# A change to a kernel

A Trainium2 kernel in Tile for eight cores. Each change is traced through the code before it is run; then its result is given, and at the end why.

## The kernel

This version passes the check below.

~~~python
from concourse import mybir
import concourse.bass as bass
from concourse.libnrt import ArmIdentity, get_dma_mask_from_physical, logical_to_physical_core_id
AF = mybir.ActivationFunctionType
ALU = mybir.AluOpType
AX = mybir.AxisListType
ET = mybir.EngineType
BF = mybir.dt.bfloat16
HF = mybir.dt.float16
F32 = mybir.dt.float32
ALL = [list(range(8))]
def input_shard_spec():
    spec = {"L0_attn_x": (("core_a", "core_b"), "hbm", None)}
    every = ("core_a", "core_b", "hbm")
    for n in ("ln_g", "ln_b", "b1", "bg", "b2"):
        spec["L0_ffn_e_" + n] = (every, None)
    for n in ("W1", "Wg", "W2"):
        spec["L0_ffn_e_" + n] = (every, None, None)
    return spec
def kernel(tc, ins, outs):
    nc = tc.nc
    with tc.sbuf_pool(name="sb", bufs=1) as sb, tc.psum_pool(name="ps", bufs=1) as pp:
        with nc.allow_low_precision(reason="half-precision matmul operands; sums stay in fp32"):
            with tc.manual_schedule(engines={ET.PE, ET.Activation, ET.DVE}):
                body(tc, ins, outs, sb, pp)
def body(tc, ins, outs, sb, pp):
    nc = tc.nc
    V, S, P, T = nc.vector, nc.scalar, nc.gpsimd, nc.tensor
    A = {k[len("L0_attn_"):]: v for k, v in ins.items() if k.startswith("L0_attn_")}
    M = {k[len("L0_ffn_"):]: v for k, v in ins.items() if k.startswith("L0_ffn_")}
    out = outs[0]
    def st(shape, dt, name):
        return sb.tile(shape, dt, name=name, tag=name)
    def pt(name, bank, dt=F32):
        return pp.tile([128, 512 if dt == F32 else 1024], dt, name=name, tag=f"bank{bank}")
    def bc(ap, axis, n):
        ap = ap.unsqueeze(axis)
        shape = list(ap.shape)
        shape[axis] = n
        return ap.broadcast_to(shape)
    fl2 = lambda ap: ap.rearrange("p a b -> p (a b)")
    fl3 = lambda ap: ap.rearrange("p a b c -> p (a b c)")
    ld = nc.sync.dma_start
    r128 = lambda a: a.rearrange("(r c) -> r c", c=128)
    kpf = lambda a: a.rearrange("(k p) f -> p k f", p=128)
    xt = st([128, 4, 256], BF, "xt")
    xsrc = A["x"][0].rearrange("(t p) d -> p t d", p=128)
    rows1 = st([18, 128], BF, "rows1")
    rowa = st([4, 128], BF, "rowa")
    wq = st([128, 2, 512], BF, "wq")
    wk = st([128, 2, 512], BF, "wk")
    wv = st([128, 2, 512], BF, "wv")
    wo = st([128, 4, 256], BF, "wo")
    for g in range(2):
        ld(out=xt[:, 2 * g:2 * g + 2, :], in_=xsrc[:, 2 * g:2 * g + 2, :])
    S.dma_start(out=wq[:], in_=kpf(A["Wq"][:, :]))
    S.preload_act_table_set("natural_log_exp_and_others")
    ld(out=rowa[:], in_=r128(A["alpha"][:, :].flatten()))
    ld(out=wk[:], in_=kpf(A["Wk"][:, :]))
    ld(out=rows1[0:4, :], in_=r128(A["bq"][:]))
    ld(out=rows1[4:8, :], in_=r128(A["bk"][:]))
    ld(out=rows1[8:12, :], in_=r128(A["bv"][:]))
    ld(out=rows1[12:16, :], in_=r128(A["aug_param"][:, :, :].flatten()))
    ld(out=rows1[16:18, :], in_=r128(A["ln_bias"][:]))
    ld(out=wo[:], in_=kpf(A["Wo"][:, :]))
    ld(out=wv[:], in_=kpf(A["Wv"][:, :]))
    gb = st([128, 256], BF, "gb")
    lnb = st([128, 256], BF, "lnb")
    bo1 = st([1, 256], BF, "bo1")
    ld(out=gb[:], in_=A["ln_scale"][:].partition_broadcast(128))
    ld(out=lnb[:], in_=A["ln_bias"][:].partition_broadcast(128))
    ld(out=bo1[:], in_=A["bo"][:].unsqueeze(0))
    sq = st([16, 256], BF, "sq")
    ld(out=sq[:], in_=M["slot_query"][0, :, :])
    W = {}
    def ldw(n):
        W[n] = st([128, 2, 256], BF, n)
        ld(out=W[n][:], in_=kpf(M[n][:, :]))
    rows2 = st([16, 128], BF, "rows2")
    for i, n in enumerate(("d_bq", "c_bq", "d_bv", "c_bv")):
        ld(out=rows2[2 * i:2 * i + 2, :], in_=r128(M[n][:]))
    for n in ("d_Wq", "d_Wk"):
        ldw(n)
    ld(out=rows2[8:12, :], in_=M["e_ln_g"][:, :].rearrange("e (r c) -> (e r) c", c=128))
    ld(out=rows2[12:16, :], in_=M["e_ln_b"][:, :].rearrange("e (r c) -> (e r) c", c=128))
    pid = nc.sync.partition_id()
    for n in ("d_Wv", "c_Wq", "c_Wo"):
        ldw(n)
    eb1 = st([1, 2, 2, 8, 128], BF, "eb1")
    ld(out=eb1[:, 0], in_=M["e_b1"][:, :].rearrange("e (f c) -> e f c", c=128).unsqueeze(0))
    ld(out=eb1[:, 1], in_=M["e_bg"][:, :].rearrange("e (f c) -> e f c", c=128).unsqueeze(0))
    def sel(t, pattern, op, base, cm):
        P.affine_select(out=t, in_=t, pattern=pattern, compare_op=op, fill=0.0, base=base, channel_multiplier=cm)
    zer = st([128, 512], HF, "zer")
    V.memset(zer[:], 0.0)
    ident = st([128, 128], HF, "ident")
    P.memset(ident[:], 1.0)
    sel(ident[:], [[-1, 128]], ALU.is_equal, 0, 1)
    eps5 = st([128, 1], F32, "eps5")
    P.memset(eps5[:], 1e-5)
    eps6 = st([128, 1], F32, "eps6")
    P.memset(eps6[:], 1e-6)
    identb = st([128, 128], BF, "identb")
    P.tensor_copy(out=identb[:], in_=ident[:])
    hm2 = st([128, 2], HF, "hm2")
    P.memset(hm2[:], 1.0)
    sel(hm2[:], [[-64, 2]], ALU.is_ge, 0, 1)
    sel(hm2[:], [[64, 2]], ALU.is_ge, 63, -1)
    ones = st([128, 128], HF, "ones")
    P.memset(ones[:], 1.0)
    hmask = st([128, 8], HF, "hmask")
    P.memset(hmask[:], 1.0)
    sel(hmask[:], [[-16, 8]], ALU.is_ge, 0, 1)
    sel(hmask[:], [[16, 8]], ALU.is_ge, 15, -1)
    ctab = st([128, 64], F32, "ctab")
    P.memset(ctab[:], 0.0)
    P.memset(ctab[:, 1:56:18], 1.0)
    ppid = nc.gpsimd.partition_id()
    cmask = st([128, 8], F32, "cmask")
    P.tensor_copy(out=cmask[:], in_=ctab[:, bass.ds(ppid * 8, 8)])
    ti = st([128, 512], F32, "ti")
    P.iota(ti[:], pattern=[[1, 512]], base=1, channel_multiplier=0, allow_small_or_imprecise_dtypes=True)
    hz = st([128, 2, 8, 4], HF, "hz")
    vt = st([128, 4, 2, 128], HF, "vt")
    selS = st([128, 16], HF, "selS")
    selSf = st([128, 16], F32, "selSf")
    iv = ident[0:16, 0:16].rearrange("p (b h q) -> p h b q", h=2, q=2)
    combo = st([16, 2, 4, 2, 2], HF, "combo")
    ndf = st([16, 4, 2, 2], F32, "ndf")
    hmaskf = st([128, 8], F32, "hmaskf")
    hmx = st([128, 8, 16], HF, "hmx")
    selq = st([3, 8, 2], HF, "selq")
    hx = st([16, 16, 16], HF, "hx")
    def dummies(n, bank, width=512):
        warm = pt("warm", bank)
        for _ in range(n):
            T.matmul(warm[:, 0:width], lhsT=zer[:, 0:128], rhs=zer[:, 0:width], start=True, stop=True)
    mv = st([128, 4, 2], F32, "mv")
    rs = st([128, 4], F32, "rs")
    b6 = [st([128, 6], F32, f"b6{t}") for t in range(4)]
    xn = st([128, 4, 256], HF, "xn")
    xT = st([128, 2, 512], HF, "xT")
    cpa = pt("cpa", 6, BF)
    cps = pt("cps", 4, BF)
    xpv = [pt(f"xps{g}", 5 + 2 * g, HF)[:, 0:512].rearrange("p (k f) -> p k f", k=2) for g in range(2)]
    cv = st([128, 16], F32, "cv")
    bq, bk, bv, au = (cv[:, 4 * i:4 * i + 4] for i in range(4))
    def rstd(dst, var, eps, scale=1.0):
        S.activation(out=dst, in_=var, func=AF.Ln, bias=eps[0:dst.shape[0]], scale=scale)
        S.activation(out=dst, in_=dst, func=AF.Exp, scale=-0.5)
    def xnorm(t):
        V.tensor_scalar(out=xn[:, t, :], in0=xt[:, t, :], scalar1=mv[:, t, 0:1], scalar2=rs[:, t:t + 1], op0=ALU.subtract, op1=ALU.mult)
    def xtrans(t):
        for k in range(2):
            T.transpose(xpv[t // 2][:, k, (t % 2) * 128:(t % 2) * 128 + 128], xn[:, t, k * 128:(k + 1) * 128], ident[:])
    nal = st([128, 4], F32, "nal")
    lnd = st([128, 4], F32, "lnd")
    dec = st([128, 4], F32, "dec")
    od2 = st([128, 4], F32, "od2")
    bvs = st([128, 4], F32, "bvs")
    hau = st([128, 4], F32, "hau")
    nld = st([128, 4], F32, "nld")
    dummies(8, 0)
    T.transpose(cpa[:, 0:4], rowa[:], identb[0:4, 0:4])
    dummies(2, 0)
    for t in (0, 1):
        V.bn_stats(out=b6[t][:], in_=xt[:, t, :])
    for t in (0, 1):
        V.bn_aggr(out=mv[:, t, :], in_=b6[t][:])
    rstd(rs[:, 0:2], mv[:, 0:2, 1], eps5)
    for t in (2, 3):
        V.bn_stats(out=b6[t][:], in_=xt[:, t, :])
    V.tensor_scalar(out=nal[:], in0=cpa[:, 0:4], scalar1=-1.0, scalar2=80.0, op0=ALU.mult, op1=ALU.min)
    for t in (2, 3):
        V.bn_aggr(out=mv[:, t, :], in_=b6[t][:])
    rstd(rs[:, 2:4], mv[:, 2:4, 1], eps5)
    S.activation(out=nal[:], in_=nal[:], func=AF.Exp)
    S.activation(out=lnd[:], in_=nal[:], func=AF.Ln, bias=1.0)
    P.tensor_scalar(out=nld[:], in0=lnd[:], scalar1=-1.0, scalar2=None, op0=ALU.mult)
    S.preload_act_table_set("exp_and_others")
    S.activation(out=dec[:], in_=lnd[:], func=AF.Exp, scale=-1.0)
    for t in (0, 1):
        xnorm(t)
        xtrans(t)
    dummies(2, 0, 256)
    for t in (2, 3):
        xnorm(t)
        xtrans(t)
    T.transpose(cps[:, 0:18], rows1[:], identb[0:18, 0:18])
    dummies(1, 0, 256)
    for g in range(2):
        V.tensor_copy(out=xT[:, :, g * 256:(g + 1) * 256], in_=xpv[g])
    V.tensor_copy(out=cv[:], in_=cps[:, 0:16])
    lbT = st([128, 2], HF, "lbT")
    V.tensor_copy(out=lbT[:], in_=cps[:, 16:18])
    P.tensor_scalar(out=hau[:], in0=au, scalar1=0.5, scalar2=None, op0=ALU.mult)
    P.tensor_scalar(out=od2[:], in0=dec[:], scalar1=-2.0, scalar2=2.0, op0=ALU.mult, op1=ALU.add)
    P.tensor_tensor(out=bvs[:], in0=od2[:], in1=bv, op=ALU.mult)
    wom = st([128, 4], F32, "wom")
    jh = st([128, 256], HF, "jh")
    junk = st([128, 512], F32, "junk")
    wop = st([128, 4, 258], HF, "wop")
    boc = st([1, 258], HF, "boc")
    gl = st([128, 256], HF, "gl")
    colf = st([128, 4], F32, "colf")
    lnbc = st([128, 256], HF, "lnbc")
    cz = st([128, 1], F32, "cz")
    vx1 = st([128, 4], F32, "vx1")
    s5 = st([128, 4], F32, "s5")
    rsi = st([128, 4], F32, "rsi")
    b6l = st([128, 6], F32, "b6l")
    lmv = st([128, 2], F32, "lmv")
    jh2 = st([128, 256], HF, "jh2")
    bom = st([1, 1], F32, "bom")
    lnm = st([128, 1], F32, "lnm")
    jhx = [jh, st([128, 256], HF, "jhb")]
    for c in range(4):
        V.tensor_scalar(out=jhx[c % 2][:], in0=wo[:, c, :], scalar1=-1.0 / 512, scalar2=None, op0=ALU.mult, op1=ALU.add, accum_out=wom[:, c:c + 1])
        P.tensor_scalar(out=wop[:, c, 0:256], in0=wo[:, c, :], scalar1=0.5, scalar2=wom[:, c:c + 1], op0=ALU.mult, op1=ALU.add)
    def pcenter(dst, src, m):
        V.tensor_scalar(out=jh[0:m.shape[0], :], in0=src, scalar1=-1.0 / 256, scalar2=None, op0=ALU.mult, op1=ALU.add, accum_out=m)
        P.tensor_scalar(out=dst, in0=src, scalar1=1.0, scalar2=m, op0=ALU.mult, op1=ALU.add)
    P.tensor_scalar(out=vx1[:], in0=mv[:, :, 1], scalar1=1.0, scalar2=1.0 + 1e-5, op0=ALU.mult, op1=ALU.add)
    colb = st([1, 1], F32, "colb")
    qs = st([128, 4, 512], HF, "qs")
    th = st([128, 4, 512], HF, "th")
    qk = st([128, 4, 512], HF, "qk")
    va = st([128, 4, 512], HF, "va")
    pwr = st([128, 4, 512], HF, "pwr")
    qpw = st([128, 4, 512], HF, "qpw")
    def power(c):
        S.activation(out=pwr[:, c, :], in_=ti[:], func=AF.Exp, scale=nld[:, c:c + 1])
    sc = pt("sc", 4)
    scv = sc[:, 0:32].rearrange("p (t h) -> p t h", h=8)
    def proj(w, c, name, bank):
        ps = pt(name, bank)
        for k in range(2):
            T.matmul(ps[:], lhsT=w[:, k, c * 128:(c + 1) * 128], rhs=xT[:, k, :], start=k == 0, stop=k == 1)
        return ps
    def scores(c):
        for t in range(4):
            T.matmul(scv[:, t, 2 * c:2 * c + 2], lhsT=qk[:, c, t * 128:(t + 1) * 128], rhs=hm2[:], start=True, stop=True)
    vps = {}
    def vevac(c):
        S.activation(out=va[:, c, :], in_=vps[c][:], func=AF.Identity, bias=bvs[:, c:c + 1], scale=od2[:, c:c + 1])
    def qkm(c):
        V.scalar_tensor_tensor(out=qk[:, c, :], in0=kps[c][:], scalar=bk[:, c:c + 1], in1=qs[:, c, :], op0=ALU.add, op1=ALU.mult)
    def qsv(c):
        S.activation(out=qs[:, c, :], in_=qps[c][:], func=AF.Identity, bias=bq[:, c:c + 1], scale=1.0)
    V.tensor_scalar(out=jh[:], in0=lnb[:], scalar1=-1.0 / 256, scalar2=None, op0=ALU.mult, op1=ALU.add, accum_out=lnm[:])
    P.tensor_scalar(out=lnbc[:], in0=lnb[:], scalar1=1.0, scalar2=lnm[:], op0=ALU.mult, op1=ALU.add)
    P.tensor_tensor(out=gl[:], in0=lnbc[:], in1=gb[:], op=ALU.mult)
    gw = st([128, 5, 256], HF, "gw")
    for i in range(4):
        gwl = P.tensor_tensor(out=gw[:, i, :], in0=wop[:, i, 0:256], in1=gl[:], op=ALU.mult)
    power(0)
    qps, kps = [], []
    for c in range(4):
        qps.append(proj(wq, c, f"q{c}", 2 * (c % 2)))
        kps.append(proj(wk, c, f"k{c}", 2 * (c % 2) + 1))
        if c >= 2:
            scores(c - 2)
        qsv(c)
        qkm(c)
    def wacc(i):
        n = 128 if i < 4 else 1
        V.tensor_scalar(out=jhx[i % 2][0:n, :], in0=gw[0:n, i, :], scalar1=1.0 / 128, scalar2=None, op0=ALU.mult, op1=ALU.add, accum_out=(colf[:, i:i + 1] if i < 4 else colb[:]))
    tanh = lambda c: S.activation(out=th[:, c, :], in_=qs[:, c, :], func=AF.Tanh, scale=hau[:, c:c + 1])
    smx = st([128, 4], F32, "smx")
    sme = st([128, 4, 8], F32, "sme")
    sms = st([128, 4], F32, "sms")
    attn = st([128, 4, 8], HF, "attn")
    u = st([128, 4, 512], HF, "u")
    asb = st([128, 4, 512], HF, "asb")
    stt = st([128, 4, 512], HF, "stt")
    prod = st([128, 4, 512], HF, "prod")
    carry = st([128, 4], F32, "carry")
    crow = [st([128, 8, 2], F32, f"crow{g}") for g in range(2)]
    crx = [st([128, 8, 2], F32, f"crx{g}") for g in range(2)]
    aps = {}
    def abro(c, bank):
        aps[c] = pt(f"a{c}", bank)
        for t in range(4):
            for j in range(2):
                T.matmul(aps[c][j * 64:j * 64 + 64, t * 128:(t + 1) * 128], lhsT=attn[:, t, 2 * c + j:2 * c + j + 1].broadcast_to([128, 64]),
                         rhs=ident[:], start=True, stop=True)
    def acopy(c):
        S.copy(out=asb[:, c, :], in_=aps[c][:])
    def center(dst, src, parts, name):
        s = st([parts, 1], F32, name + "cs")
        S.activation(out=junk[0:parts, 0:256], in_=src, func=AF.Identity, scale=-1.0 / 256, accum_out=s[:])
        S.activation(out=dst, in_=src, func=AF.Identity, bias=s[:])
    def umul(c):
        if c == 0:
            return V.tensor_tensor(out=u[:, c, :], in0=va[:, c, :], in1=aps[c][:], op=ALU.mult)
        return P.tensor_tensor(out=u[:, c, :], in0=va[:, c, :], in1=asb[:, c, :], op=ALU.mult)
    def scan(c):
        V.tensor_tensor_scan(out=stt[:, c, :], data0=dec[:, c:c + 1].broadcast_to([128, 512]), data1=u[:, c, :],
                             initial=0.0, op0=ALU.mult, op1=ALU.add)
    def gate(c, E):
        return E.tensor_tensor(out=prod[:, c, :], in0=stt[:, c, :], in1=qs[:, c, :], op=ALU.mult)
    def qpower(c):
        V.tensor_tensor(out=qpw[:, c, :], in0=qs[:, c, :], in1=pwr[:, c, :], op=ALU.mult)
    def state(g):
        V.tensor_tensor(out=crow[g][:], in0=bc(stt[:, 2 * g:2 * g + 2, 511], 1, 8), in1=bc(cmask[:], 2, 2), op=ALU.mult)
        with tc.collective(replica_groups=ALL, shared_outs=[crx[g][:]], sems=1, stream=f"s1{g}") as cc:
            inc = cc.remote_dma_broadcast_einops(crx[g][:], crow[g][:], remote_sem=cc.sems[0], rearrange="R p S f -> S p R f")
            cc.wait_inc(cc.sems[0], inc, acquire=[crx[g][:]])
    wopc = st([128, 4, 258], HF, "wopc")
    def carried(g):
        V.tensor_reduce(out=carry[:, 2 * g:2 * g + 2], in_=crx[g][:].rearrange("p r c -> p c r"), axis=AX.X, op=ALU.add)
        for c in (2 * g, 2 * g + 1):
            V.tensor_scalar(out=wopc[:, c, 0:257], in0=wop[:, c, 0:257], scalar1=carry[:, c:c + 1], scalar2=None, op0=ALU.mult)
    wps = []
    def wtile(g):
        wps.append(pt(f"w{g}", (1, 2, 0, 3)[g]))
    def wmm(lhs, rhs, first=False, last=False):
        for t in range(4):
            T.matmul(wps[t][:, 0:257], lhsT=lhs[:, t * 128:(t + 1) * 128], rhs=rhs[:, 0:257], start=first, stop=last)
    vps[0] = proj(wv, 0, "v0", 5)
    scores(2)
    tanh(0)
    vevac(0)
    dummies(1, 7)
    scores(3)
    vps[1] = proj(wv, 1, "v1", 6)
    V.tensor_scalar(out=jhx[1][0:1, :], in0=bo1[:], scalar1=-1.0 / 256, scalar2=None, op0=ALU.mult, op1=ALU.add, accum_out=bom[:])
    V.tensor_reduce(out=smx[:], in_=scv, axis=AX.X, op=ALU.max)
    V.tensor_tensor(out=sme[:], in0=scv, in1=bc(smx[:], 2, 8), op=ALU.subtract)
    S.activation(out=sme[:], in_=sme[:], func=AF.Exp, scale=0.125)
    V.bn_stats(out=b6l[:], in_=lnb[:])
    V.tensor_reduce(out=sms[:], in_=sme[:], axis=AX.X, op=ALU.add)
    V.reciprocal(out=sms[:], in_=sms[:])
    V.tensor_tensor(out=attn[:], in0=sme[:], in1=bc(sms[:], 2, 8), op=ALU.mult)
    dummies(2, 7)
    abro(0, 0)
    abro(1, 2)
    vps[2] = proj(wv, 2, "v2", 7)
    abro(2, 3)
    vps[3] = proj(wv, 3, "v3", 1)
    abro(3, 4)
    vevac(1)
    for c in range(1, 4):
        acopy(c)
        if c < 3:
            vevac(c + 1)
    wacc(0)
    wacc(1)
    umul(0)
    V.bn_aggr(out=lmv[:], in_=b6l[:])
    scan(0)
    with tc.issue_after(gwl.ins):
        umul(1)
        umul(2)
        u3 = umul(3)
    wacc(2)
    wacc(3)
    V.tensor_copy(out=wop[:, :, 256], in_=colf[:])
    scan(1)
    state(0)
    with tc.issue_after(u3.ins):
        P.tensor_scalar(out=boc[:, 0:256], in0=bo1[:], scalar1=1.0, scalar2=bom[:], op0=ALU.mult, op1=ALU.add)
        P.tensor_tensor(out=gw[0:1, 4, :], in0=boc[:, 0:256], in1=gl[0:1, :], op=ALU.mult)
        P.tensor_scalar(out=cz[:], in0=lmv[:, 1:2], scalar1=1.0, scalar2=1e-5, op0=ALU.mult, op1=ALU.add)
    scan(2)
    scan(3)
    state(1)
    with tc.issue_after(u3.ins):
        gate(0, P)
        g1last = gate(1, P)
    for c in range(1, 4):
        power(c)
    for c in range(1, 4):
        tanh(c)
    wacc(4)
    V.tensor_copy(out=boc[:, 256:257], in_=colb[:])
    carried(0)
    qpower(0)
    qpower(1)
    gate(2, V)
    gate(3, V)
    qpower(2)
    qpower(3)
    carried(1)
    worow = st([1, 258], HF, "worow")
    rps = pt("rps", 7)
    dummies(10, 5)
    for c in range(4):
        T.matmul(rps[0:1, 0:257], lhsT=ones[:, 0:1], rhs=wop[:, c, 0:257], start=c == 0, stop=False)
    for t in range(4):
        wtile(t)
    wmm(th[:, 0], wop[:, 0], first=True)
    dummies(4, 5)
    wmm(th[:, 1], wop[:, 1])
    dummies(2, 5)
    wmm(th[:, 2], wop[:, 2])
    T.matmul(rps[0:1, 0:257], lhsT=ones[0:1, 0:1], rhs=boc[:, 0:257], start=False, stop=True)
    S.copy(out=worow[:, 0:257], in_=rps[0:1, 0:257])
    S.preload_act_table_set("natural_log_exp_and_others")
    wmm(th[:, 3], wop[:, 3])
    for t in range(4):
        T.matmul(wps[t][:, 0:257], lhsT=ones[0:1, :], rhs=worow[:, 0:257], start=False, stop=False)
    for c in range(2):
        wmm(qpw[:, c], wopc[:, c])
    for c in (0, 2, 3, 1):
        wmm(prod[:, c], wop[:, c])
    wmm(qpw[:, 2], wopc[:, 2])
    wmm(qpw[:, 3], wopc[:, 3], last=True)
    c2p = pt("c2p", 6, BF)
    T.transpose(c2p[:, 0:16], rows2[:], identb[0:16, 0:16])
    for k in range(2):
        T.transpose(c2p[:, 16 + k * 16:32 + k * 16], sq[:, k * 128:(k + 1) * 128], identb[0:16, 0:16])
    wkv = c2p[:, 64:576].rearrange("p (c d) -> p c d", d=256)
    for c in range(2):
        for k in range(2):
            T.transpose(wkv[:, c, k * 128:(k + 1) * 128], W["d_Wk"][:, k, c * 128:(c + 1) * 128], identb[:])
    cv2 = st([128, 16], F32, "cv2")
    dbq, cbq, dbv, cbv = (cv2[:, 2 * i:2 * i + 2] for i in range(4))
    egc, ebc = cv2[:, 8:12], cv2[:, 12:16]
    sqT = st([128, 2, 16], HF, "sqT")
    wkT = st([128, 2, 256], HF, "wkT")
    cbvb = st([128, 2], HF, "cbvb")
    dbq4 = st([128, 4], F32, "dbq4")
    qd = pt("qd", 5)
    for t in range(4):
        for k in range(2):
            T.matmul(qd[:, 32 + t:33 + t], lhsT=xT[:, k, t * 128:(t + 1) * 128], rhs=lbT[:, k:k + 1], start=k == 0, stop=k == 1)
    qdT = st([128, 2, 16], HF, "qdT")
    qdb = st([128, 2, 8, 16], HF, "qdb")
    G = st([128, 2, 256], HF, "G")
    cboc = st([1, 256], HF, "cboc")
    up = pt("up", 7)
    upv = up[:, 0:128].rearrange("p (g e f b) -> p g e f b", g=2, e=2, f=8)
    for g in range(2):
        for e in range(2):
            for f in range(8):
                T.matmul(upv[:, g, e, f, :], lhsT=eb1[:, g, e, f, :], rhs=ones[0:1, 0:4], start=g == e == f == 0, stop=False)
    sq3 = st([3, 256], BF, "sq3")
    cbo = st([1, 256], BF, "cbo")
    b2 = st([2, 256], BF, "b2")
    w1 = st([128, 2, 2, 1024], BF, "w1")
    wg = st([128, 2, 2, 1024], BF, "wg")
    w2 = st([128, 2, 8, 256], BF, "w2")
    with tc.issue_after(g1last.ins):
        for e in range(2):
            for w in (w1, wg, w2):
                P.tensor_copy(out=w[0:8, e, 0, 0:1], in_=crx[1][0:8, 0, 0:1])
    ld(out=sq3[0:2, :], in_=M["slot_query"][0, bass.ds(pid * 2, 2), :])
    ld(out=sq3[2:3, :], in_=M["d_bo"][:].unsqueeze(0))
    ld(out=cbo[:], in_=M["c_bo"][:].unsqueeze(0))
    ld(out=b2[:], in_=M["e_b2"][:, :])
    ld(out=w1[:, 0], in_=kpf(M["e_W1"][0, :, :]))
    for n in ("d_Wo", "c_Wk", "c_Wv"):
        ldw(n)
    ld(out=wg[:, 0], in_=kpf(M["e_Wg"][0, :, :]))
    ld(out=w1[:, 1], in_=kpf(M["e_W1"][1, :, :]))
    ld(out=wg[:, 1], in_=kpf(M["e_Wg"][1, :, :]))
    for e in range(2):
        ld(out=w2[:, e], in_=kpf(M["e_W2"][e, :, :]))
    x1 = st([128, 4, 256], F32, "x1")
    am = st([128, 4, 256], HF, "am")
    ez = st([128, 4, 256], HF, "ez")
    dgs = st([128, 4, 2, 128], HF, "dgs")
    v2 = st([128, 4], F32, "v2")
    r2 = st([128, 4], F32, "r2")
    r2s = st([128, 4], F32, "r2s")
    s4 = st([128, 4], F32, "s4")
    t1 = st([128, 4], F32, "t1")
    t2 = st([128, 4], F32, "t2")
    r4 = st([128, 4], F32, "r4")
    co = st([128, 4, 4], F32, "co")
    co4 = st([128, 4, 4], F32, "co4")
    b7 = [st([128, 6], F32, f"b7{t}") for t in range(4)]
    m7 = st([128, 4, 2], F32, "m7")
    xT2 = st([128, 2, 512], HF, "xT2")
    jact = [st([128, 256], F32, f"jact{i}") for i in range(2)]
    jq = st([128, 4, 256], HF, "jq")
    p_, rz, nmu, sd = (co[:, :, j] for j in range(4))
    def ssq(src, acc, t, bias=0.0):
        S.activation(out=jact[t % 2][:], in_=src, func=AF.Square, bias=bias, accum_out=acc[:, t:t + 1])
    def bst(src, t):
        V.bn_stats(out=b7[t][:], in_=src)
        V.bn_aggr(out=m7[:, t, :], in_=b7[t][:])
    wpv = lambda t: wps[t][:, 0:256]
    ga, gb2 = slice(0, 2), slice(2, 4)
    zt = st([128, 512], HF, "zt")
    P.memset(zt[:], 0.0)
    V.reciprocal(out=rsi[:], in_=rs[:])
    V.tensor_copy(out=sd, in_=rsi[:])
    def gated(n, bank, width=512):
        V.memset(zt[:, 0:1], 0.0)
        warm = pt("warm", bank)
        for _ in range(n):
            T.matmul(warm[:, 0:width], lhsT=zt[:, 0:128], rhs=zt[:, 0:width], start=True, stop=True)
    def amul(t):
        V.tensor_tensor(out=am[:, t, :], in0=wpv(t), in1=gb[:], op=ALU.mult)
        return P.tensor_tensor(out=jq[:, t, :], in0=xn[:, t, :], in1=am[:, t, :], op=ALU.mult)
    lnx = st([128, 4], F32, "lnx")
    rz2 = st([128, 4], F32, "rz2")
    def ln_exp(dst, src, bias, scale=1.0, both=None):
        S.activation(out=lnx[:], in_=src, func=AF.Ln, bias=bias, scale=scale)
        S.activation(out=dst, in_=lnx[:], func=AF.Exp, scale=-0.5)
        if both is not None:
            S.activation(out=both[:], in_=lnx[:], func=AF.Exp, scale=-1.0)
    TT = lambda o, i0, i1, op: V.tensor_tensor(out=o, in0=i0, in1=i1, op=op)
    for t in range(4):
        amul(t)
        ssq(wpv(t), v2, t)
    ln_exp(r2[:], v2[:], eps6[:], 1.0 / 256)
    zv = lambda t: V.scalar_tensor_tensor(out=t1[:, t:t + 1], in0=m7[:, t, 1:2], scalar=r2[:, t:t + 1], in1=wps[t][:, 256:257], op0=ALU.mult, op1=ALU.add)
    for t in range(4):
        bst(am[:, t, :], t)
        if t == 2:
            zv(0)
            zv(1)
    zv(2)
    zv(3)
    S.copy(out=cv2[:], in_=c2p[:, 0:16])
    S.copy(out=sqT[:], in_=c2p[:, 16:48].rearrange("p (k s) -> p k s", s=16))
    S.activation(out=dbq4[:], in_=c2p[:, 0:4], func=AF.Identity, scale=0.25)
    S.copy(out=cbvb[:], in_=c2p[:, 6:8])
    for c in range(2):
        for k in range(2):
            T.matmul(qd[:, c * 16:(c + 1) * 16], lhsT=W["d_Wq"][:, k, c * 128:(c + 1) * 128], rhs=sqT[:, k, :], start=k == 0, stop=k == 1)
    for c in range(2):
        S.activation(out=qdT[:, c, :], in_=qd[:, c * 16:(c + 1) * 16], func=AF.Identity, bias=dbq4[:, c:c + 1], scale=0.25)
    late = P.tensor_tensor(out=qdb[:], in0=bc(qdT[:], 2, 8), in1=bc(bc(hmask[:], 2, 16), 1, 2), op=ALU.mult)
    TT(t1[:], t1[:], r2[:], ALU.mult)
    dummies(6, 4)
    for t in range(2):
        S.activation(out=jact[t][:], in_=jq[:, t, :], func=AF.Identity, scale=1.0 / 128, accum_out=s4[:, t:t + 1])
    ln_exp(rz, t1[:], cz[:], both=rz2)
    S.copy(out=wkT[:], in_=wkv)
    V.scalar_tensor_tensor(out=s5[:], in0=qd[:, 32:36], scalar=1.0 / 128, in1=rsi[:], op0=ALU.mult, op1=ALU.mult)
    TT(r2s[:], r2[:], rsi[:], ALU.mult)
    for t in range(2, 4):
        V.tensor_scalar(out=jhx[t % 2][:], in0=jq[:, t, :], scalar1=1.0 / 128, scalar2=None, op0=ALU.mult, op1=ALU.add, accum_out=s4[:, t:t + 1])
    TT(t2[:], s4[:], r2s[:], ALU.mult)
    TT(t2[:], t2[:], s5[:], ALU.add)
    TT(t2[:], t2[:], rz, ALU.mult)
    V.scalar_tensor_tensor(out=rz2[:], in0=rz2[:], scalar=-1e-5, in1=vx1[:], op0=ALU.mult, op1=ALU.add)
    TT(t2[:], t2[:], rz2[:], ALU.add)
    ln_exp(r4[:], t2[:], 0.0)
    TT(p_, rz, r2[:], ALU.mult)
    V.scalar_tensor_tensor(out=nmu, in0=p_, scalar=-1.0, in1=m7[:, :, 0], op0=ALU.mult, op1=ALU.mult)
    gps = pt("gps", 4)
    gv = gps[:].rearrange("p (k c h) -> p k c h", k=2, c=2)
    for k in range(2):
        for c in range(2):
            T.matmul(gv[:, k, c, :], lhsT=wkT[:, c, k * 128:(k + 1) * 128], rhs=qdb[:, c].rearrange("p h s -> p (h s)"), start=True, stop=True)
    gated(2, 5)
    S.copy(out=G[:], in_=gps[:].rearrange("p (k f) -> p k f", k=2))
    with tc.issue_after(late.ins):
        P.tensor_copy(out=hmaskf[:], in_=hmask[:])
        P.tensor_copy(out=hmx[:], in_=bc(hmask[:], 2, 16))
        P.memset(selq[:], 1.0)
        sel(selq[0:2], [[0, 8], [-1, 2]], ALU.is_equal, 0, 1)
        P.memset(hx[:], 1.0)
        sel(hx[:], [[-1, 16], [0, 16]], ALU.is_equal, 0, 1)
    V.tensor_reduce(out=selSf[:], in_=ident[:].rearrange("p (h s) -> p s h", s=16), axis=AX.X, op=ALU.add)
    V.tensor_copy(out=selS[:], in_=selSf[:])
    TT(co4[:], co[:], bc(r4[:], 2, 4), ALU.mult)
    for t in range(4):
        for i, j in enumerate((0, 3)):
            V.tensor_scalar(out=dgs[:, t, i, :], in0=ident[:], scalar1=co4[:, t, j:j + 1], scalar2=None, op0=ALU.mult)
        if t in (0, 1):
            S.activation(out=ez[:, t, :], in_=lnbc[:], func=AF.Identity, bias=co4[:, t, 2:3], scale=co4[:, t, 1:2])
        else:
            late2 = P.tensor_scalar(out=ez[:, t, :], in0=lnbc[:], scalar1=co4[:, t, 1:2], scalar2=co4[:, t, 2:3], op0=ALU.mult, op1=ALU.add)
    for g in range(2):
        x2v = [pt(f"x2p{g}{k}", 2 * g + k) for k in range(2)]
        for i in range(2):
            t = 2 * g + i
            for k in range(2):
                f = slice(k * 128, (k + 1) * 128)
                o = x2v[k][:, i * 128:(i + 1) * 128]
                T.matmul(o, lhsT=am[:, t, f], rhs=dgs[:, t, 0, :], start=True, stop=False)
                T.matmul(o, lhsT=xn[:, t, f], rhs=dgs[:, t, 1, :], start=False, stop=False)
                T.matmul(o, lhsT=ez[:, t, f], rhs=ident[:], start=False, stop=True)
        for k in range(2):
            (V.tensor_copy if k == 0 else S.copy)(out=xT2[:, k, g * 256:(g + 1) * 256], in_=x2v[k][:, 0:256])
    with tc.issue_after(late2.ins):
        for t in range(4):
            P.tensor_scalar(out=x1[:, t, :], in0=lnbc[:], scalar1=rz[:, t:t + 1], scalar2=nmu[:, t:t + 1], op0=ALU.mult, op1=ALU.add)
            P.tensor_tensor(out=x1[:, t, :], in0=x1[:, t, :], in1=xt[:, t, :], op=ALU.add)
    sT = [pt(f"sT{c}", 3 + c) for c in range(2)]
    nm = st([128, 2], F32, "nm")
    ls = st([128, 2], F32, "ls")
    PT = st([128, 2, 512], HF, "PT")
    Pm = st([128, 2, 512], HF, "Pm")
    rl = st([128, 2], F32, "rl")
    lse = st([128, 2], F32, "lse")
    lm = st([128, 2, 8], F32, "lm")
    om = st([128, 2, 8, 16], HF, "om")
    selr = st([128, 2, 16], HF, "selr")
    for c in range(2):
        for k in range(2):
            T.matmul(sT[c][:], lhsT=G[:, k, c * 128:(c + 1) * 128], rhs=xT2[:, k, :], start=k == 0, stop=k == 1)
        V.tensor_reduce(out=nm[:, c:c + 1], in_=sT[c][:], axis=AX.X, op=ALU.max, negate=True)
        S.activation(out=PT[:, c, :], in_=sT[c][:], func=AF.Exp, bias=nm[:, c:c + 1], accum_out=ls[:, c:c + 1])
    for g in range(2):
        vp = pt(f"dv{g}", 5 + g)
        for i in range(2):
            ts = slice((2 * g + i) * 128, (2 * g + i + 1) * 128)
            for k in range(2):
                T.matmul(vp[:, i * 256:(i + 1) * 256], lhsT=xT2[:, k, ts], rhs=W["d_Wv"][:, k, :], start=k == 0, stop=k == 1)
        (V.tensor_copy if g == 0 else S.copy)(out=vt[:, 2 * g:2 * g + 2], in_=vp[:].rearrange("p (t c f) -> p t c f", t=2, c=2))
    S.activation(out=lse[:], in_=ls[:], func=AF.Ln)
    center(cboc[:], cbo[:], 1, "cboc")
    op = pt("op", 3)
    sxp = pt("sxp", 4)
    sxl = pt("sxl", 2)
    opv = op[:, 0:256].rearrange("p (c f) -> p c f", c=2)
    ptp = [pt(f"ptp{c}", c, HF) for c in range(2)]
    for c in range(2):
        for t in range(4):
            T.transpose(ptp[c][:, t * 128:(t + 1) * 128], PT[:, c, t * 128:(t + 1) * 128], ident[:])
        V.tensor_copy(out=Pm[:, c, :], in_=ptp[c][:, 0:512])
        if c == 0:
            V.reciprocal(out=rl[:], in_=ls[:])
    for c in range(2):
        V.tensor_scalar(out=selr[:, c, :], in0=selS[:], scalar1=rl[:, c:c + 1], scalar2=64.0, op0=ALU.mult, op1=ALU.mult)
        for t in range(4):
            T.matmul(opv[:, c, :], lhsT=Pm[:, c, t * 128:(t + 1) * 128], rhs=vt[:, t, c, :], start=t == 0, stop=t == 3)
    V.tensor_tensor(out=lse[:], in0=lse[:], in1=nm[:], op=ALU.subtract)
    V.tensor_tensor(out=lm[:], in0=bc(hmaskf[:], 1, 2), in1=bc(lse[:], 2, 8), op=ALU.mult)
    T.matmul(sxl[0:16, 0:16], lhsT=selSf[:], rhs=fl2(lm[:]), start=True, stop=True)
    V.scalar_tensor_tensor(out=om[:].rearrange("p c h d -> p c (h d)"), in0=opv, scalar=1.0 / 64,
                           in1=bc(hmx[:].rearrange("p h d -> p (h d)"), 1, 2), op0=ALU.mult, op1=ALU.mult)
    for c in range(2):
        T.matmul(sxp[0:16, c * 128:(c + 1) * 128], lhsT=selr[:, c, :], rhs=om[:, c].rearrange("p h d -> p (h d)"), start=True, stop=True)
    sx = st([16, 144], F32, "sx")
    rx = st([16, 144], F32, "rx")
    V.tensor_copy(out=sx[:, 128:144], in_=sxl[0:16, 0:16])
    S.copy(out=sx[:, 0:128].bitcast(HF), in_=sxp[0:16, 0:256])
    with tc.collective(replica_groups=ALL, shared_outs=[rx[:]], sems=1, stream="s2") as cc:
        inc = cc.remote_dma_broadcast_einops(rx[:], sx[:], remote_sem=cc.sems[0], rearrange="R (S q) f -> S (R q) f")
        cc.wait_inc(cc.sems[0], inc, acquire=[rx[:]])
    rxb = rx[:, 0:128].bitcast(HF)
    for h in range(2):
        V.tensor_copy(out=combo[:, 0, :, h], in_=iv[:, 0])
        V.tensor_tensor(out=combo[:, 1, :, h], in0=iv[:, 1], in1=iv[:, 0], op=ALU.subtract)
        V.tensor_tensor(out=ndf[:, :, h], in0=iv[:, 0], in1=iv[:, 1], op=ALU.subtract)
    cbq4 = dbq4[:, 2:4]
    cq = st([128, 2, 512], HF, "cq")
    for c in range(2):
        qp = pt(f"cq{c}", 5 + c)
        for k in range(2):
            T.matmul(qp[:], lhsT=W["c_Wq"][:, k, c * 128:(c + 1) * 128], rhs=xT2[:, k, :], start=k == 0, stop=k == 1)
        S.activation(out=cq[:, c, :], in_=qp[:], func=AF.Identity, bias=cbq4[:, c:c + 1], scale=0.25)
    cwm = st([128, 2], F32, "cwm")
    cwo = st([128, 2, 256], HF, "cwo")
    for c in range(2):
        V.tensor_scalar(out=jh[:], in0=W["c_Wo"][:, c, :], scalar1=-1.0 / 256, scalar2=None, op0=ALU.mult, op1=ALU.add, accum_out=cwm[:, c:c + 1])
    for c in range(2):
        V.tensor_scalar(out=cwo[:, c, :], in0=W["c_Wo"][:, c, :], scalar1=cwm[:, c:c + 1], scalar2=None, op0=ALU.add)
    dummies(2, 3, 512)
    gpid = nc.partition_id()
    ep = pt("ep", 0)
    epo = ep[:, 0:64].rearrange("p (c s) -> p c s", c=2)
    ewx = ep[:, 64:96].rearrange("p (c s) -> p c s", c=2)
    ew = ep[0:16, 128:144]
    T.matmul(ew, lhsT=rx[:, 128:144], rhs=ndf[:].rearrange("p b h q -> p (b h q)"), start=True, stop=True)
    for c in range(2):
        T.matmul(epo[:, c, :], lhsT=rxb[:, c * 128:(c + 1) * 128], rhs=combo[:].rearrange("p a b h q -> p (a b h q)"), start=True, stop=True)
    wsm = st([16, 16], F32, "wsm")
    wsh = st([16, 16], HF, "wsh")
    eo0 = st([128, 2, 16], F32, "eo0")
    eod = st([128, 2, 16], F32, "eod")
    S.activation(out=wsm[:], in_=ew, func=AF.Exp)
    V.tensor_scalar(out=wsm[:], in0=wsm[:], scalar1=1.0, scalar2=None, op0=ALU.add)
    V.reciprocal(out=wsh[:], in_=wsm[:])
    for c in range(2):
        S.activation(out=eo0[:, c, :], in_=epo[:, c, 0:16], func=AF.Identity, bias=dbv[:, c:c + 1], scale=1.0)
    V.tensor_copy(out=eod[:], in_=epo[:, :, 16:32])
    for c in range(2):
        T.matmul(ewx[:, c, :], lhsT=hx[:, c * 8:(c + 1) * 8, :].rearrange("p h d -> p (h d)"), rhs=wsh[:], start=True, stop=True)
    eo = st([128, 2, 16], HF, "eo")
    V.tensor_tensor(out=eod[:], in0=ewx, in1=eod[:], op=ALU.mult)
    V.tensor_tensor(out=eo[:], in0=eod[:], in1=eo0[:], op=ALU.add)
    eop = pt("eop", 1)
    yp = pt("yp", 2)
    sq16 = fl2(selq[:])
    T.matmul(eop[0:16, 0:256], lhsT=sq16, rhs=sq3[:], start=True, stop=False)
    for c in range(2):
        T.matmul(eop[0:16, 0:256], lhsT=eo[:, c, :], rhs=W["d_Wo"][:, c, :], start=False, stop=c == 1)
    ypT = yp[:, 0:32].rearrange("p (k n) -> p k n", k=2)
    for k in range(2):
        f = slice(k * 128, (k + 1) * 128)
        T.matmul(ypT[:, k, :], lhsT=sq3[:, f], rhs=sq16, start=k == 0, stop=False)
        T.matmul(ypT[:, k, :], lhsT=b2[:, f], rhs=selq[0:2].rearrange("p a q -> p (a q)"), start=False, stop=False)
        for c in range(2):
            T.matmul(ypT[:, k, :], lhsT=W["d_Wo"][:, c, f], rhs=eo[:, c, :], start=False, stop=False)
    crp = pt("crp", 4)
    for c in range(2):
        T.matmul(crp[0:1, 0:256], lhsT=cbvb[:, c:c + 1], rhs=cwo[:, c, :], start=c == 0, stop=False)
    T.matmul(crp[0:1, 0:256], lhsT=ones[0:1, 0:1], rhs=cboc[:], start=False, stop=True)
    crow2 = st([1, 256], HF, "crow2")
    e6 = st([16, 6], F32, "e6")
    emv = st([16, 2], F32, "emv")
    ers = st([16, 1], F32, "ers")
    hb = st([16, 256], HF, "hb")
    V.bn_stats(out=e6[:], in_=eop[0:16, 0:256])
    V.bn_aggr(out=emv[:], in_=e6[:])
    rstd(ers[:], emv[:, 1:2], eps5)
    S.activation(out=crow2[:], in_=crp[0:1, 0:256], func=AF.Identity, scale=1.0 / 16)
    S.preload_act_table_set("exp_and_others")
    V.tensor_scalar(out=hb[:], in0=eop[0:16, 0:256], scalar1=emv[:, 0:1], scalar2=ers[:], op0=ALU.subtract, op1=ALU.mult)
    htp = pt("htp", 3, HF)
    for k in range(2):
        T.transpose(htp[:, k * 16:(k + 1) * 16], hb[:, k * 128:(k + 1) * 128], ident[0:16, 0:16])
    hT = st([128, 2, 2, 4], HF, "hT")
    hv = htp[:, 0:32].rearrange("p (k b h q) -> p k b h q", k=2, b=4, h=2)
    hg = st([128, 2, 2, 4], F32, "hg")
    col = lambda m: bc(m.rearrange("p (q k) -> p k q", k=2), 3, 4)
    V.tensor_tensor(out=hg[:], in0=hv[:, :, :, 0, :].rearrange("p k b q -> p k q b"), in1=col(egc), op=ALU.mult)
    V.tensor_tensor(out=hT[:], in0=hg[:], in1=col(ebc), op=ALU.add)
    for e in range(2):
        for g, wt in enumerate((w1, wg)):
            for f in range(8):
                for k in range(2):
                    T.matmul(upv[:, g, e, f, :], lhsT=wt[:, e, k, f * 128:(f + 1) * 128], rhs=hT[:, k, e, :], start=False, stop=(e == g == k == 1 and f == 7))
    TH = st([128, 2, 64], F32, "TH")
    S.activation(out=TH[:], in_=up[:, 0:128].rearrange("p (g n) -> p g n", g=2), func=AF.Tanh, scale=0.5)
    S.preload_act_table_set("natural_log_exp_and_others")
    V.scalar_tensor_tensor(out=TH[:], in0=TH[:], scalar=1.0, in1=up[:, 0:128].rearrange("p (g n) -> p g n", g=2), op0=ALU.add, op1=ALU.mult)
    V.scalar_tensor_tensor(out=hz[:].rearrange("p e f b -> p (e f b)"), in0=TH[:, 0], scalar=0.25, in1=TH[:, 1], op0=ALU.mult, op1=ALU.mult)
    def x1sum(t):
        V.scalar_tensor_tensor(out=x1[:, t, :], in0=am[:, t, :], scalar=p_[:, t:t + 1], in1=x1[:, t, :], op0=ALU.mult, op1=ALU.add)
    for e in range(2):
        for k in range(2):
            for f in range(8):
                T.matmul(ypT[:, k, :].rearrange("p (b h q) -> p b h q", b=4, h=2)[:, :, :, e], lhsT=w2[:, e, f, k * 128:(k + 1) * 128],
                         rhs=bc(hz[:, e, f, :], 2, 2), start=False, stop=e == k == 1 and f == 7)
    dummies(3, 3)
    x1sum(0)
    og = st([128, 8, 4], HF, "og")
    org = st([128, 8, 4], HF, "org")
    V.tensor_copy(out=og[:].rearrange("p s (k q) -> p s k q", k=2), in_=ypT.rearrange("p k (s q) -> p s k q", q=2))
    for t in range(1, 4):
        x1sum(t)
    with tc.collective(replica_groups=ALL, shared_outs=[org[:]], sems=1, stream="s3") as cc:
        inc = cc.remote_dma_broadcast_einops(org[:], og[:], remote_sem=cc.sems[0], rearrange="R p S f -> S p R f")
        cc.wait_inc(cc.sems[0], inc, acquire=[org[:]])
    everyf = st([128, 8, 512], F32, "every")
    every = everyf[:].bitcast(BF)
    kv = pt("kv", 6)
    kvv = kv[:, 0:64].rearrange("p (a c s) -> p a c s", a=2, c=2)
    kvb = st([128, 2, 2, 16, 8], HF, "kvb")
    for a, wn in enumerate(("c_Wk", "c_Wv")):
        for c in range(2):
            for k in range(2):
                T.matmul(kvv[:, a, c, :].rearrange("p (r q) -> p r q", q=2), lhsT=W[wn][:, k, c * 128:(c + 1) * 128], rhs=org[:, :, 2 * k:2 * k + 2], start=k == 0, stop=k == 1)
        if a == 0:
            dummies(1, 3)
        V.tensor_tensor(out=kvb[:, a], in0=bc(kvv[:, a], 3, 8), in1=bc(bc(hmask[:], 1, 16), 1, 2), op=ALU.mult)
    K = lambda a, c: kvb[:, a, c].rearrange("p s h -> p (s h)")
    VW = st([128, 2, 256], HF, "VW")
    at = st([128, 2, 512], HF, "at")
    yo = st([128, 4, 256], BF, "yo")
    fv = st([128, 4], F32, "fv")
    fr = st([128, 4], F32, "fr")
    sps, cn, csm, sbx, abx = [], [], [], [], []
    for g in range(2):
        sps.append(pt(f"cs{g}", g))
        for i in range(2):
            t = 2 * g + i
            for c in range(2):
                T.matmul(sps[g][:, i * 256 + c * 128:i * 256 + c * 128 + 128], lhsT=cq[:, c, t * 128:(t + 1) * 128], rhs=K(0, c), start=True, stop=True)
    vwp = pt("vwp", 5)
    for c in range(2):
        T.matmul(vwp[:, c * 256:(c + 1) * 256], lhsT=K(1, c), rhs=cwo[:, c, :], start=c == 0, stop=False)
    T.matmul(vwp[:].rearrange("p (c f) -> p c f", c=2), lhsT=ones[0:1, :], rhs=bc(crow2[:], 1, 2), start=False, stop=True)
    for t in range(4):
        cn.append(st([128, 2, 8], F32, f"cn{t}"))
        csm.append(st([128, 2, 8], F32, f"csm{t}"))
        sbx.append(st([128, 2, 16, 8], HF, f"sb{t}"))
        abx.append(st([128, 2, 16, 8], HF, f"ab{t}"))
    rch = [st([128, 2, 8], HF, f"rch{t}") for t in range(4)]
    spv = lambda t: sps[t // 2][:, (t % 2) * 256:(t % 2) * 256 + 256]
    fps = {}
    def fM(t):
        V.tensor_reduce(out=cn[t][:], in_=spv(t).rearrange("p (c s h) -> p c h s", c=2, s=16), axis=AX.X, op=ALU.max)
    def fS(t):
        V.tensor_tensor(out=sbx[t][:], in0=spv(t).rearrange("p (c s h) -> p c s h", c=2, s=16), in1=bc(cn[t][:], 2, 16), op=ALU.subtract)
    def fE(t):
        S.activation(out=sbx[t][:], in_=sbx[t][:], func=AF.Exp)
    def fC1(t):
        V.tensor_reduce(out=csm[t][:], in_=sbx[t][:].rearrange("p c s h -> p c h s"), axis=AX.X, op=ALU.add)
    def fC2(t):
        V.reciprocal(out=rch[t][:], in_=csm[t][:])
    def fC3(t):
        V.tensor_tensor(out=abx[t][:], in0=sbx[t][:], in1=bc(rch[t][:], 2, 16), op=ALU.mult)
    def fT(t):
        ap = pt(f"at{t}", (3, 4, 3, 4)[t], HF)
        for c in range(2):
            T.transpose(ap[:, c * 128:c * 128 + 128], abx[t][:, c].rearrange("p s h -> p (s h)"), ident[:])
        S.copy(out=at[:, :, t * 128:(t + 1) * 128], in_=ap[:, 0:256].rearrange("p (c f) -> p c f", c=2))
    fo = lambda t: fps[t][:, 0:256]
    def vwc(_):
        S.copy(out=fl2(VW[:]), in_=vwp[:])
    def fO(t):
        fps[t] = pt(f"f{t}", (2, 7, 6, 5)[t])
        for c in range(2):
            T.matmul(fo(t), lhsT=at[:, c, t * 128:(t + 1) * 128], rhs=VW[:, c, :], start=c == 0, stop=c == 1)
    def fQ(t):
        S.activation(out=junk[:, 0:256], in_=fo(t), func=AF.Square, accum_out=fv[:, t:t + 1])
    def fR(t):
        rstd(fr[:, t:t + 1], fv[:, t:t + 1], eps5, 1.0 / 256)
    def fY(t):
        V.scalar_tensor_tensor(out=yo[:, t, :], in0=fo(t), scalar=fr[:, t:t + 1], in1=x1[:, t, :], op0=ALU.mult, op1=ALU.add)
    def own(g):
        nc.sync.dma_start(out=outv[:, 0, 2 * g:2 * g + 2, :], in_=yo[:, 2 * g:2 * g + 2, :])
    outv = out[:, :, :].rearrange("b (h t p) d -> p (b h) t d", p=128, h=2)
    def send(t):
        f = slice(t * 256, (t + 1) * 256)
        with tc.collective(replica_groups=ALL, shared_outs=[every[:, :, f]], sems=1, stream=f"s4{t}") as cc:
            for arm in tc.SwitchCoreId(n=128, engines=[ET.Pool]):
                me = arm.logical % 8
                pa = ArmIdentity(logical_to_physical_core_id(arm.logical - me), n=128).pa
                if me:
                    cc.remote_dma(every[:, me, f], yo[:, t, :], remote_sem=cc.sems[0], pid=pa.pnc, routing_id=pa.rid,
                                  dma_engine_mask=get_dma_mask_from_physical(arm.pa.phys, pa.phys))
                else:
                    cc.wait_entry_barrier(synchronizes=[every[:, :, f]])
                    n = 0
                    for r in range(1, 8):
                        src = ArmIdentity(logical_to_physical_core_id(arm.logical + r), n=128).pa
                        n += bin(get_dma_mask_from_physical(src.phys, arm.pa.phys)).count("1")
                    cc.wait_inc(cc.sems[0], n, acquire=[every[:, :, f]])
    fD = lambda n: dummies(n, 7)
    for op_ in (fM, 0), (fS, 0), (fE, 0), (vwc, 0), (fM, 1), (fC1, 0), (fC2, 0), (fS, 1), (fD, 2), (fC3, 0), (fE, 1), (fT, 0), (fM, 2), (fC1, 1), (fS, 2), \
            (fC2, 1), (fE, 2), (fO, 0), (fC3, 1), (fQ, 0), (fT, 1), (fM, 3), (fR, 0), (fS, 3), (fC1, 2), (fE, 3), (fO, 1), (fC2, 2), \
            (fY, 0), (fC3, 2), (fQ, 1), (fT, 2), (fC1, 3), (fR, 1), (fC2, 3), (fO, 2), (fC3, 3), (fQ, 2), (fY, 1), (fT, 3), (fR, 2), (fO, 3), (fQ, 3), (fY, 2), \
            (fR, 3), (fY, 3):
        op_[0](op_[1])
    for t in range(4):
        send(t)
    with tc.If(gpid == 0):
        for t in range(4):
            nc.sync.dma_start(out=outv[:, 1:8, t, :], in_=every[:, 1:8, t * 256:(t + 1) * 256])
            if t in (0, 2):
                own(t // 2)
~~~

## The check

Each version is built for the chip and then run in the instruction-level simulator with its race detector on. The run must end, and the outputs must be finite and agree with the reference within bounds. A version can fail by a data race, a semaphore race, a deadlock, NaN or inf, wrong values, a read of memory that it has not written, or a refusal by the build. The simulator fills memory that was never written with NaN and refuses most reads of bytes that still belong to an earlier tile. Tile gives a tile its slot at its first write; tiles of one tag take their slots in the order in which the code first writes them, while other ready work may be reordered; a deadlock over slots is found when the kernel is built. The race detector takes semaphore waits and drains, with what follows from them, as order. Queue order serves between TensorE's matmuls and transposes, except in the row-tile case below; on another engine it does not order a compute instruction's write after an earlier compute instruction's read, whatever the distance. It also counts as data races, when nothing orders them, two engines on one PSUM bank and 32-partition quadrant, reads included; two matmuls from different row tiles of one tiling mode into one bank and quadrant; and two Pool instructions in which different Q7 cores both read or both write the same 16 partitions, the cores being counted from each operand's start partition. A wait on an engine's compute instruction covers its earlier compute instructions. Most reads of SBUF or PSUM bytes last written under another tensor's name are refused, padding included.

## Change 1, to the kernel above

~~~diff
--- before.py
+++ after.py
@@ -293,14 +293,14 @@
     def umul(c):
         if c == 0:
             return V.tensor_tensor(out=u[:, c, :], in0=va[:, c, :], in1=aps[c][:], op=ALU.mult)
-        return P.tensor_tensor(out=u[:, c, :], in0=va[:, c, :], in1=asb[:, c, :], op=ALU.mult)
+        return (V if c == 3 else P).tensor_tensor(out=u[:, c, :], in0=va[:, c, :], in1=asb[:, c, :], op=ALU.mult)
     def scan(c):
         V.tensor_tensor_scan(out=stt[:, c, :], data0=dec[:, c:c + 1].broadcast_to([128, 512]), data1=u[:, c, :],
                              initial=0.0, op0=ALU.mult, op1=ALU.add)
     def gate(c, E):
         return E.tensor_tensor(out=prod[:, c, :], in0=stt[:, c, :], in1=qs[:, c, :], op=ALU.mult)
-    def qpower(c):
-        V.tensor_tensor(out=qpw[:, c, :], in0=qs[:, c, :], in1=pwr[:, c, :], op=ALU.mult)
+    def qpower(c, E):
+        return E.tensor_tensor(out=qpw[:, c, :], in0=qs[:, c, :], in1=pwr[:, c, :], op=ALU.mult)
     def state(g):
         V.tensor_tensor(out=crow[g][:], in0=bc(stt[:, 2 * g:2 * g + 2, 511], 1, 8), in1=bc(cmask[:], 2, 2), op=ALU.mult)
         with tc.collective(replica_groups=ALL, shared_outs=[crx[g][:]], sems=1, stream=f"s1{g}") as cc:
@@ -328,7 +328,7 @@
     V.tensor_reduce(out=smx[:], in_=scv, axis=AX.X, op=ALU.max)
     V.tensor_tensor(out=sme[:], in0=scv, in1=bc(smx[:], 2, 8), op=ALU.subtract)
     S.activation(out=sme[:], in_=sme[:], func=AF.Exp, scale=0.125)
-    V.bn_stats(out=b6l[:], in_=lnb[:])
+    qpower(0, V)
     V.tensor_reduce(out=sms[:], in_=sme[:], axis=AX.X, op=ALU.add)
     V.reciprocal(out=sms[:], in_=sms[:])
     V.tensor_tensor(out=attn[:], in0=sme[:], in1=bc(sms[:], 2, 8), op=ALU.mult)
@@ -340,70 +340,74 @@
     vps[3] = proj(wv, 3, "v3", 1)
     abro(3, 4)
     vevac(1)
+    tanh(1)
     for c in range(1, 4):
         acopy(c)
         if c < 3:
             vevac(c + 1)
+    with tc.issue_after(gwl.ins):
+        P.tensor_scalar(out=boc[:, 0:256], in0=bo1[:], scalar1=1.0, scalar2=bom[:], op0=ALU.mult, op1=ALU.add)
+        gwl = P.tensor_tensor(out=gw[0:1, 4, :], in0=boc[:, 0:256], in1=gl[0:1, :], op=ALU.mult)
     wacc(0)
     wacc(1)
+    wacc(2)
     umul(0)
-    V.bn_aggr(out=lmv[:], in_=b6l[:])
     scan(0)
     with tc.issue_after(gwl.ins):
         umul(1)
-        umul(2)
-        u3 = umul(3)
-    wacc(2)
+        u3 = umul(2)
     wacc(3)
     V.tensor_copy(out=wop[:, :, 256], in_=colf[:])
     scan(1)
     state(0)
-    with tc.issue_after(u3.ins):
-        P.tensor_scalar(out=boc[:, 0:256], in0=bo1[:], scalar1=1.0, scalar2=bom[:], op0=ALU.mult, op1=ALU.add)
-        P.tensor_tensor(out=gw[0:1, 4, :], in0=boc[:, 0:256], in1=gl[0:1, :], op=ALU.mult)
-        P.tensor_scalar(out=cz[:], in0=lmv[:, 1:2], scalar1=1.0, scalar2=1e-5, op0=ALU.mult, op1=ALU.add)
+    wacc(4)
+    V.tensor_copy(out=boc[:, 256:257], in_=colb[:])
     scan(2)
+    umul(3)
     scan(3)
     state(1)
     with tc.issue_after(u3.ins):
         gate(0, P)
         g1last = gate(1, P)
+    for c in range(2, 4):
+        tanh(c)
     for c in range(1, 4):
         power(c)
-    for c in range(1, 4):
-        tanh(c)
-    wacc(4)
-    V.tensor_copy(out=boc[:, 256:257], in_=colb[:])
+    with tc.issue_after(g1last.ins):
+        g1last = qpower(1, P)
+    V.bn_stats(out=b6l[:], in_=lnb[:])
+    V.bn_aggr(out=lmv[:], in_=b6l[:])
+    with tc.issue_after(g1last.ins):
+        P.tensor_scalar(out=cz[:], in0=lmv[:, 1:2], scalar1=1.0, scalar2=1e-5, op0=ALU.mult, op1=ALU.add)
     carried(0)
-    qpower(0)
-    qpower(1)
+    gate(3, V)
     gate(2, V)
-    gate(3, V)
-    qpower(2)
-    qpower(3)
+    qpower(2, V)
+    qpower(3, V)
     carried(1)
     worow = st([1, 258], HF, "worow")
     rps = pt("rps", 7)
-    dummies(10, 5)
+    for t in range(4):
+        wtile(t)
+    dummies(2, 5)
+    wmm(th[:, 0], wop[:, 0], first=True)
+    wmm(th[:, 1], wop[:, 1])
     for c in range(4):
         T.matmul(rps[0:1, 0:257], lhsT=ones[:, 0:1], rhs=wop[:, c, 0:257], start=c == 0, stop=False)
-    for t in range(4):
-        wtile(t)
-    wmm(th[:, 0], wop[:, 0], first=True)
-    dummies(4, 5)
-    wmm(th[:, 1], wop[:, 1])
-    dummies(2, 5)
+    T.matmul(rps[0:1, 0:257], lhsT=ones[0:1, 0:1], rhs=boc[:, 0:257], start=False, stop=True)
     wmm(th[:, 2], wop[:, 2])
-    T.matmul(rps[0:1, 0:257], lhsT=ones[0:1, 0:1], rhs=boc[:, 0:257], start=False, stop=True)
     S.copy(out=worow[:, 0:257], in_=rps[0:1, 0:257])
     S.preload_act_table_set("natural_log_exp_and_others")
     wmm(th[:, 3], wop[:, 3])
+    dummies(1, 5)
+    wmm(prod[:, 0], wop[:, 0])
+    wmm(prod[:, 1], wop[:, 1])
     for t in range(4):
         T.matmul(wps[t][:, 0:257], lhsT=ones[0:1, :], rhs=worow[:, 0:257], start=False, stop=False)
-    for c in range(2):
-        wmm(qpw[:, c], wopc[:, c])
-    for c in (0, 2, 3, 1):
-        wmm(prod[:, c], wop[:, c])
+    wmm(qpw[:, 0], wopc[:, 0])
+    wmm(prod[:, 3], wop[:, 3])
+    wmm(prod[:, 2], wop[:, 2])
+    wmm(qpw[:, 1], wopc[:, 1])
     wmm(qpw[:, 2], wopc[:, 2])
     wmm(qpw[:, 3], wopc[:, 3], last=True)
     c2p = pt("c2p", 6, BF)
~~~

### Trace

Step 1, inventory.
- `umul`: c = 3 moves from Pool to VectorE and touches u, va, asb (SBUF, fp16).
- `qpower`: takes an engine and returns the instruction.
- `b6l` statistics leave the softmax. `qpower(0, V)` takes that place and touches qs, pwr, qpw slice 0.
- `tanh(1)` moves before `acopy(1)`.
- The boc row and `gw[0:1, 4, :]` move ahead of the umuls, and `gwl` is rebound to the second.
- `wacc(2)` precedes `umul(0)`; `u3` now names `umul(2)`.
- `wacc(4)` and the boc column 256 copy move after `state(0)`; `umul(3)` goes between `scan(2)` and `scan(3)`.
- Tanh 2 and 3 precede power 1 to 3. `qpower(1, P)` follows gate 1, then `b6l`, `lmv` and `cz`. `g1last` is rebound. VectorE runs gate 3 before gate 2.
- TensorE: `wtile` calls come first; rps (bank 7), dummies (bank 5) and the terms of w0..w3 (banks 1, 2, 0, 3) are reordered.

Step 2, VectorE umul(3). Could it read va or asb slice 3 unwritten? The Activation trace runs `vevac(1)`, `tanh(1)`, `acopy(1)`, `vevac(2)`, `acopy(2)`, `vevac(3)`, `acopy(3)`. All of it is traced before `umul(3)`, so the read dependence becomes a wait. Both inputs are [128, 512] in SBUF and start at partition 0, so the two-quadrant hang that the Trainium skill describes under "Two Vector instructions with no wait between them" does not arise. `scan(3)` follows it and reads u slice 3. `scan(2)` needs Pool's `umul(2)`, which is traced earlier.

Step 3, early qpower(0). pwr slice 0 comes from `power(0)`, traced before the projection loop. qs slice 0 comes from `qsv(0)` in that loop. Neither is rewritten afterwards, and qpw slice 0 has one writer. The operands are 512 columns each. The new call sits between the exponential on sme and the reduce of sms, and shares no bytes with either. Its name and `tanh` are both bound before use.

Step 4, th. `tanh(1)` reads qs slice 1 and hau, both present by then. Every slice of th still has one call: 0, 1, then `range(2, 4)`. Is the Activation table right? Tanh and Exp both lie in `exp_and_others`, preloaded earlier, and the natural-log preload is still after the worow copy. All four powers are traced before it.

Step 5, boc and gw row 4. boc columns 0 to 255 read bo1 and bom. bom's producer, the VectorE `accum_out=bom[:]`, is traced after `vps[1]`, before the moved Pool code. gw row 4 reads boc and gl row 0, and gl was produced before the gw loop. `wacc(4)` then reads `gw[0:1, 4, :]` with n = 1 and writes colb; the copy to `boc[:, 256:257]` follows. The writers precede the readers in the new trace. Pool operands here all start at partition 0, so core 0 serves the one partition in every operand. No split of cores differs between neighbours.

Step 6, can the Pool order form a cycle? Pool is not in the manual set, so the edges matter. The row 4 pair follows the old `gwl`; umul(1) and umul(2) follow the new one. The pair needs bom from VectorE, whose instruction is ahead of `smx`, long before any wait on an umul. `wacc(2)` before `umul(0)` needs only gw slice 2 from Pool, which does not depend on `umul(0)`. `wacc(3)` needs gw slice 3, also earlier. `scan(1)` needs umul(1), which needs the pair and `acopy(1)`. Activation waits there only on TensorE's `abro`, whose attn comes from VectorE before those waccs. No backward edge appears.

Step 7, collectives. Could a wait for exchange 0 on one core hold up the producer of another core's send? Send 0 needs crow0 after `scan(1)`, hence umul(1). Send 1 needs `scan(3)`, hence VectorE's umul(3) and Pool's umul(2). If Pool waits for exchange 0 ahead of umul(2), every core has send 0 available without umul(2), so that wait ends. VectorE meets `carried(0)` only after crow1 and `bn_aggr`, so neither send 1 nor `cz` depends on it. Streams, tiles and semaphore counts are untouched.

Step 8, the tail of this Pool block. gate 0 and gate 1 follow `umul(2)` through u3. `qpower(1, P)` reads pwr slice 1 from `power(1)`, traced just above, and is SBUF only, which is legal for GpSimd. `cz` needs lmv; its pair `bn_stats`, `bn_aggr` is traced directly before it. The first use of cz is far below, in `ln_exp(rz, ...)`. The w1, wg, w2 marker copies follow the rebound g1last and still read `crx[1][0:8, 0, 0:1]`; no instruction above waits on the DMA loads that follow them. The queue is acyclic.

Step 9, jhx buffers. `wacc(2)` and `wacc(4)` reuse jhx[0] as discarded output on VectorE, as does wacc(0), and nobody reads it. The useful results are the separate columns of colf and colb. colf is complete (0, 1, 2, 3) at `V.tensor_copy(out=wop[:, :, 256], in_=colf[:])`, and that copy is traced ahead of `carried`, which reads columns 0:257.

Step 10, PSUM slots. Bank 5: v0 is freed by `vevac(0)`, then warm tiles, then qd. Bank 7: the warm tiles and v2 are gone after `vevac(2)`, then rps. w0 in bank 1 waits for v3's `vevac(3)`. w1 in bank 2 waits for `acopy(1)`. w2 in bank 0 waits for VectorE's `umul(0)`. w3 in bank 3 waits for `acopy(2)`. None of these readers depends on a later TensorE instruction. `wtile` before rps only changes tile calls in distinct tags.

Step 11, accumulation. `first=True` is on th slice 0 for all four tiles and precedes everything else in banks 0 to 3. The terms are th 0..3, prod 0, 1, 3, 2, worow, and qpw 0, 1, 2, 3: thirteen as before, each once, with stop on qpw 3. rps opens with c = 0, adds c = 1..3 and then boc. Nothing else starts in bank 7 in between, so the rule in the Trainium skill's PSUM page, that a second first_mm clears an open group's bits, is not met. The K = 1 matmul comes right after the K = 128 ones in one bank. These are a 32-row and a 128-row tile, not two row tiles of one mode, so the check's row-tile clause does not cover them.

Step 12, cross-engine order around worow. The Activation copy waits for the last rps matmul, which waits for boc column 256. VectorE produces that before `scan(2)`. TensorE reaches rps after th 0 and 1 only, both of which Activation issues before that copy. th 2 and th 3 also precede the copy on Activation. prod 0 and 1 need Pool's gates, which need scans 0 and 1. prod 3 and 2, qpw 2 and 3, and the wopc slices come from VectorE in an order that needs nothing from TensorE's later matmuls.

Step 13, weighing. No fault was met. The sum into w0..w3 is the same set in another order, with only fp32 rounding differing. The riskiest new access is VectorE's `umul(3)` reading asb slice 3 beside Pool work. It is closed by `acopy(c)` in the loop traced before it. The forecast is a pass.

Verdict before the run: it passes the check (chance of passing: 88 in 100).

### Result

The version passed the check.

## Why change 1 passed

A near version read memory that it had not written, or went out of bounds:

~~~text
concourse.bass_interp.WorkerFailure: Worker process crashed during simulation: 1 (exit code 1), 5 (exit code 1), 6 (exit code 1)
Worker 1 raised RuntimeError: Attempt to read data for sbuf tensor pwr_301 (id: 84) accessed memory that's uninitialized
(The other workers' errors are in this exception's `raised`, and on stderr.)
~~~

From that version to this one:

~~~diff
--- before.py
+++ after.py
@@ -370,4 +370,8 @@
         gate(0, P)
         g1last = gate(1, P)
+    for c in range(2, 4):
+        tanh(c)
+    for c in range(1, 4):
+        power(c)
     with tc.issue_after(g1last.ins):
         g1last = qpower(1, P)
@@ -376,8 +380,4 @@
     with tc.issue_after(g1last.ins):
         P.tensor_scalar(out=cz[:], in0=lmv[:, 1:2], scalar1=1.0, scalar2=1e-5, op0=ALU.mult, op1=ALU.add)
-    for c in range(2, 4):
-        tanh(c)
-    for c in range(1, 4):
-        power(c)
     carried(0)
     gate(3, V)
~~~

The easiest place to break is the moved read of `pwr` in `qpower(1, P)`. Its input `pwr[:, 1, :]` has one writer, the Activation instruction of `power(1)`. This version writes `for c in range(1, 4): power(c)` above `g1last = qpower(1, P)`, so the read is recorded after its writer and Pool waits for it.

The near version had that loop below `qpower(1, P)`, after `cz`. Tile takes dependences from the order in which the code is written. A read placed first has no writer to wait for, and the later write can only be ordered behind it. Pool would then read slice 1 before anything filled it. The message says just that: `sbuf tensor pwr_301` was read while uninitialized. It names no slice or instruction. Slice 1 is likely, since `power(0)` stood before the projections and the VectorE calls for slices 2 and 3 came after the loop.

The tanh loop moved too, but no read of `th` stood between its two places. The deciding rule, read after write by trace order, comes from the code and from how Tile tracks accesses; the message agrees. In the starting kernel all four `qpower` calls stood below the power loop.

On a chip. No chip run of this version is shown, and a pass in the simulator leaves that open.

The trace in hindsight. The forecast was right. Step 8 decided it: `qpower(1, P)` reads slice 1 "from `power(1)`, traced just above", the very order the near run lacked. Recounted: thirteen terms go into each of w0 to w3, and the banks of `wtile` are 1, 2, 0, 3. Step 13 named `umul(3)` as the riskiest access, while the near run shows the read of `pwr` was the delicate one. The pass settles the slot order of step 10 at the build and, for the simulator, the row-tile question of step 11 and the cycles of steps 6, 7 and 12. No step rested on left-out lines.

To carry over. When a call is moved earlier or to another engine in a Tile kernel, find for each slice it reads every instruction that writes what it needs, and check that these writers stand above the new place in the code.
